# A change to a kernel

A Trainium2 kernel in raw Bass. Each change is traced through the code before it is run; then its result is given, and at the end why.

## The inputs

The reference program's inputs, by name, type and shape:

~~~text
L0_attn_x: float32 [4, 512, 128]
L0_attn_Wq: float32 [128, 128]
L0_attn_bq: float32 [128]
L0_attn_Wk: float32 [128, 128]
L0_attn_bk: float32 [128]
L0_attn_Wv: float32 [128, 256]
L0_attn_bv: float32 [256]
L0_attn_Wg: float32 [128, 256]
L0_attn_bg: float32 [256]
L0_attn_Wo: float32 [256, 128]
L0_attn_bo: float32 [128]
L0_ffn_wqkv: float32 [2, 128, 1536]
L0_ffn_q_scale: float32 [2, 64]
L0_ffn_k_scale: float32 [2, 64]
L0_ffn_wo: float32 [2, 512, 128]
L0_ffn_ln_g: float32 [2, 128]
L0_ffn_ln_b: float32 [2, 128]
L0_ffn_w1: float32 [2, 128, 682]
L0_ffn_b1: float32 [2, 682]
L0_ffn_w2: float32 [2, 341, 128]
L0_ffn_b2: float32 [2, 128]
L1_attn_Wk: float32 [128, 128]
L1_attn_Wq: float32 [128, 128]
L1_attn_Wv: float32 [128, 128]
L1_attn_Wo: float32 [128, 128]
L1_attn_bo: float32 [128]
L1_attn_kln_g: float32 [8]
L1_attn_kln_b: float32 [8]
L1_attn_qln_g: float32 [8]
L1_attn_qln_b: float32 [8]
L1_ffn_w1_w: float32 [512, 128]
L1_ffn_w1_s: float32 [512]
L1_ffn_w2_w: float32 [512, 128]
L1_ffn_w2_s: float32 [512]
L1_ffn_h1_w: float32 [512, 512]
L1_ffn_h1_s: float32 [512]
L1_ffn_h2_w: float32 [512, 512]
L1_ffn_h2_s: float32 [512]
L1_ffn_w3_w: float32 [128, 512]
L1_ffn_w3_s: float32 [128]
~~~

## The kernel

This version passes the check below. Parts that the changes do not touch are left out, as marked.

~~~python
from contextlib import ExitStack
import concourse.bass as bass
from concourse import mybir
ALU = mybir.AluOpType
ACT = mybir.ActivationFunctionType
F32 = mybir.dt.float32
F32R = mybir.dt.float32r
I32 = mybir.dt.int32
BF16 = mybir.dt.bfloat16
AX = mybir.AxisListType.X
P = 128
S = 512
NT = 4
G = 8
D = 128
H1, K1, V1 = 16, 8, 16
# ... lines 17 to 21 left out
def offsets(parts):
    at, out = 0, {}
    for name, width in parts:
        out[name] = (at, width)
        at += width
    return out, at
WEIGHTS, WEIGHTS_WIDTH = offsets(
# ... lines 29 to 31 left out
    + [("qkv3", 3 * D), ("wo3", D)]
    + [("f1", 512), ("f2", 512), ("h1", 2048), ("h2", 2048), ("w3", 4 * D), ("s4", 16)])
WEIGHT_CUTS = [0, WEIGHTS["wo1"][0], WEIGHTS["qkv2_0"][0], WEIGHTS["qkv2_1"][0], WEIGHTS["f1"][0], WEIGHTS_WIDTH]
ROWS, ROWS_WIDTH = offsets(
# ... lines 36 to 46 stand in the diff
    with ExitStack() as ctx:
        def sb(name, shape, dt=F32):
            return ctx.enter_context(nc.sbuf_tensor(name, shape, dt))
        def sem(name):
            return ctx.enter_context(nc.semaphore(name))
        W = sb("weights", [P, WEIGHTS_WIDTH])
        R = sb("rowconsts", [P, ROWS_WIDTH])
        C = sb("consts_sb", [P, CONSTS_WIDTH])
        xM = sb("x_tokens", [P, G, D])
        xi = sb("x_inner", [P, G, D])
        hT = sb("x_features", [P, 2, S + 1])
        table2 = sb("rotary2", [P, 2, 2, NT, 2, D2])
        band_bf = sb("band_bf", [P, 2, P], BF16)
        ident_bf = sb("ident_bf", [P, P], BF16)
        neghalf = sb("neghalf", [P, 1])
        stats = sb("bn", [P, 12])
        meanvar = sb("meanvar", [P, 4, 2])
        vareps = sb("vareps", [P, 4])
# ... lines 65 to 72 stand in the diff
        STAGING = 19600
        arena = sb("arena", [P, ARENA])
        def carve(sizes):
            offs, end = offsets(sizes)
            assert end <= ARENA, end
            return {k: arena[:, a:a + w] for k, (a, w) in offs.items()}
# ... lines 79 to 84 left out
        def c_(name):
            a, n = CONSTS[name]
            return C[:, a:a + n]
        ident = c_("ident")
        VW = H1 * (V1 + 1)
        a1 = carve([("qT", 2 * S), ("kT", 2 * S), ("scaled", 4 * S), ("v", G * VW), ("gate", G * 256),
                    ("kM", 2 * S), ("state", 2 * VW), ("statetmp", VW), ("on", 256), ("cen", 512), ("sq", 256),
# ... lines 92 to 135 left out
        PT3 = [a3[n].rearrange("p (h d) -> p h d", h=4) for n in ("PT0", "PT1", "PT2")]
# ... lines 137 to 146 left out
        mx3 = a3["mx"].rearrange("p (i t h) -> p i t h", i=2, t=NT)
        r3 = a3["r"].rearrange("p (t h) -> p t h", t=NT)
        a4 = carve([("h0", 2 * 4 * S), ("h1", 2 * 4 * S), ("silu", 1024), ("z", 256), ("t", 256)])
        h04 = a4["h0"].rearrange("p (b k s) -> p b k s", b=2, k=4)
        h14 = a4["h1"].rearrange("p (b k s) -> p b k s", b=2, k=4)
# ... lines 152 to 154 left out
        banks = ctx.enter_context(nc.psum_tensor("bank", [P, 8 * 512], F32))
        psum = [banks[:, 512 * i:512 * i + 512] for i in range(8)]
        def pair_view(i):
            return banks[:, 1024 * i:1024 * i + 1024].rearrange("p (h j) -> p h j", h=2)
# ... lines 159 to 163 left out
        masks_loaded = sem("masks_loaded")
# ... lines 165 to 169 left out
        def counter(name):
            s = sem(name)
            cleared.append(s)
            return s
# ... lines 174 to 189 left out
        (pads_ready, pe_hT, hT_ready, pe_q, pe_k, pe_v, sq_ready, ss_ready, rn_ready, qn_ready, swapped_ready,
         rot_ready, pe_qT, pe_kT, qT_ready, kz_ready, vA_ready, pe_S, smx_ready, P_ready, pe_PT,
         PT2_ready, pe_O, o_ready, pe_oT, oT_ready, pe_wo2, xa_ready, pe_hs, hs_kept, hn_ready, pe_wg, pe_wa, gel_ready,
         hh_ready, xb2_ready, pe_w2, xf_ready) = (counter(n) for n in (
# ... lines 194 to 198 left out
        vS_landed = [counter(f"vS_landed{i}") for i in range(4)]
        (strips_blank, centred3, pe_qkv3, cen3_ready, sq3_ready, ss3_read, v3_ready, scaled3, affine3, affine_step,
         strips_ready, pe_qS, pe_kS, qS_ready, kS_ready, pe_A, mx_ready, negmax_ready, pe_qS2, qS2_ready,
         pe_B, E_ready, pe_V, oS_ready, pe_oS, oN_ready, pe_oN, oNT_ready, pe_wo3, z3_ready) = (counter(n) for n in (
             "strips_blank", "centred3", "pe_qkv3", "cen3_ready", "sq3_ready", "ss3_read", "v3_ready", "scaled3",
             "affine3", "affine_step", "strips_ready", "pe_qS", "pe_kS", "qS_ready", "kS_ready", "pe_A", "mx_ready",
             "negmax_ready", "pe_qS2", "qS2_ready", "pe_B", "E_ready", "pe_V", "oS_ready", "pe_oS", "oN_ready",
# ... lines 206 to 211 stand in the diff
        place = {}
        last = [None] * 8
        turn = [0]
        def take(pe, key, until, bank=None):
            if bank is None:
# ... lines 217 to 220 left out
            last[bank] = until
            place[key] = bank
            return psum[bank]
        def held(key):
            return psum[place[key]]
# ... lines 226 to 231 left out
        def pair_end(eng, it):
            eng.drain().then_inc(arrived, 1)
            eng.wait_ge(go, it + 1)
# ... lines 235 to 261 stand in the diff
        for n in range(2 * G):
            total[n % 4] += 16
            vS_count[n] = total[n % 4]
# ... lines 265 to 267 left out
        LN1, LN2, LN3, LN4 = 0, 8, 32, 40
        def tile(t):
            return slice(1 + t * P, 1 + (t + 1) * P)
        block = ctx.enter_context(nc.Block())
        @block.tensor
        def _(pe):
            def transposes(bank, sources, n=None):
                for i, src in enumerate(sources):
                    mm = pe.transpose(bank[:, i * P:(i + 1) * P], src, ident)
                return mm
# ... lines 278 to 281 left out
            def retention():
# ... lines 283 to 300 left out
                def scores(g):
# ... lines 302 to 307 left out
                def outputs(g):
# ... lines 309 to 316 left out
                    for h in range(H1):
                        if h % 4 == 0:
                            pe.wait_ge(PT1_ready, 4 * g + h // 4 + 1)
                        mm = pe.matmul(bank[:, 17 * h:17 * h + 17], PT1[:, g % 2, h, :], v1[:, g, h, :],
                                       start=(t == 0 and h == 0), stop=(h == H1 - 1), skip_group_check=True)
                    mm.then_inc(pe_o1, 1)
# ... lines 323 to 328 left out
                def project(g):
# ... lines 330 to 335 left out
                    for k in range(2):
                        mm = pe.matmul(bank[:, 0:P], yT1[:, g % 2, k * P:(k + 1) * P],
                                       w_("wo1")[:, k * P:(k + 1) * P], start=(k == 0), stop=(k == 1))
                    mm.then_inc(pe_wo1, 1)
# ... lines 340 to 346 left out
            def window_layer(l):
                src = xM if l == 0 else xi
                for s in range(G + 5):
                    g = s
                    if g < G:
                        n = G * l + g
                        b, t = divmod(g, NT)
                        if t == 0:
# ... lines 355 to 360 left out
                            transposes(bank, [src[:, 4 * b + j, :] for j in range(NT)]).then_inc(pe_hT, 1)
                            pe.wait_ge(hT_ready, i + 1)
                        for j, (name, done, until) in enumerate((("q", pe_q, (swapped_ready, 2 * n + 1)),
# ... lines 364 to 366 left out
                            pe.matmul(bank[:], hT[:, b, t * P:(t + 1) * P], w_(f"qkv2_{l}")[:, 512 * j:512 * j + 512],
                                      start=True, stop=True).then_inc(done, 1)
                    g = s - 4
                    if 0 <= g < G:
# ... lines 371 to 373 left out
                        mm = pe.matmul(bank[:, 0:64], c_("shift"), xi[:, g, 64:P], start=True, stop=(g % NT == 0))
                        if g % NT:
                            mm = pe.matmul(bank[:, 0:64], c_("carry"), xi[:, g - 1, 64:P], start=False, stop=True)
                        mm.then_inc(pe_hs, 1)
# ... lines 378 to 394 left out
                    if 0 <= g < G:
# ... lines 396 to 398 left out
                        for c in range(2):
# ... lines 400 to 404 left out
                            for i in range(4):
                                h = 4 * c + i
                                for w in range(2):
                                    mm = pe.matmul(bank[64 * w:64 * w + 64, i * P:(i + 1) * P],
# ... lines 409 to 411 left out
                            mm.then_inc(pe_S, 1)
# ... lines 413 to 420 left out
                    if 0 <= g < G:
# ... lines 422 to 424 left out
                        for c in range(2):
                            pe.wait_ge(PT2_ready, 2 * n + c + 1)
                            bank = take(pe, ("O", n, c), [(o_ready, 2 * n + c + 1)])
                            for i in range(4):
                                h = 4 * c + i
                                for w, v in ((0, vS2), (1, vA2)):
                                    mm = pe.matmul(bank[64 * w:64 * w + 64, 65 * i:65 * i + 65],
                                                   PT2[:, g % 2, h, 64 * w:64 * w + 64], v[:, n % 4, h, :],
                                                   start=True, stop=True)
                            mm.then_inc(pe_O, 1)
                    g = s - 3
                    if 0 <= g < G:
# ... lines 437 to 439 left out
                        for k in range(4):
                            mm = pe.matmul(bank[:, 0:P], oT2[:, g % 2, k, :],
                                           w_(f"wo2_{l}")[:, k * P:(k + 1) * P], start=(k == 0), stop=(k == 3))
                        mm.then_inc(pe_wo2, 1)
# ... lines 444 to 447 left out
            def gelu_layer(l):
                for kb in range(3):
                    widen(l, 1, kb)
                for g in range(G):
# ... lines 452 to 456 left out
                    for kb, K in enumerate(KB):
                        mm = pe.matmul(bank[:, 0:P], hh2[0:K, b, kb, t * P:(t + 1) * P],
                                       w_(f"w2_{l}")[0:K, kb * P:(kb + 1) * P], start=(kb == 0), stop=(kb == 2))
                    mm.then_inc(pe_w2, 1)
            def widen(l, b, kb):
                i, K = 3 * (2 * l + b) + kb, KB[kb]
                pe.wait_ge(hT_ready, 4 * l + 2 + b + 1)
                for name, at, done, until in (("wg", HID, pe_wg, gel_ready), ("wa", 0, pe_wa, hh_ready)):
                    bank = take(pe, (name, i), [(until, i + 1)])
                    pe.matmul(bank[0:K, :], w_(f"w1_{l}")[:, at + kb * P:at + kb * P + K],
                              hT[:, b, 1:S + 1], start=True, stop=True).then_inc(done, 1)
            def normed(l, g):
# ... lines 469 to 474 left out
                mm = pe.transpose(held(("hT", i))[:, t * P:(t + 1) * P], hn2[:, g % 2, :], ident)
                mm.then_inc(pe_hT, 1)
            def causal():
# ... lines 478 to 487 left out
                def strip_sources(src, u):
                    b, quad = divmod(u, 4)
                    return [src[:, 4 * b + t, 4 * quad:4 * quad + 4, :].rearrange("p h r -> p (h r)")
# ... lines 491 to 495 left out
                def k_strips(u):
                    bank = take(pe, ("kS", u), [(kS_ready, u + 1)], bank=6)
                    transposes(bank, strip_sources(KS, u)).then_inc(pe_kS, 1)
                def shifted_strips(u):
                    pe.wait_ge(negmax_ready, u + 1)
                    bank = take(pe, ("qS2", u), [(qS2_ready, u + 1)], bank=6)
                    transposes(bank, strip_sources(QS, u)).then_inc(pe_qS2, 1)
                def next_pair(key, until):
                    i = filled[0] % 3
                    filled[0] += 1
                    for n in range(2):
# ... lines 507 to 553 stand in the diff
                                           PT3[group][:, h, at:at + (NT - t) * P],
                                           start=(t == 0), stop=(t == 2), skip_group_check=True)
                    mm.then_inc(pe_V, 1)
                def head_outputs(u):
                    bank = take(pe, ("oS", u), [(oN_ready, u + 1)], bank=6)
                    pe.wait_ge(oS_ready, u + 1)
                    transposes(bank, [oS3[:, t * P:(t + 1) * P] for t in range(NT)]).then_inc(pe_oS, 1)
# ... lines 561 to 565 left out
                def finish(g, bank):
                    b, t = divmod(g, NT)
                    pe.wait_ge(oNT_ready, b + 1)
                    bank = take(pe, ("wo3", g), [(z3_ready, g + 1)], bank=bank)
                    pe.matmul(bank[:, 0:P], hT[:, b, tile(t)], w_("wo3"), start=True, stop=True).then_inc(pe_wo3, 1)
                pe.wait_ge(centred3, 1)
                features3(0)
                pe.wait_ge(xT_ready, 3)
                for g in range(NT):
                    project(g, g)
# ... lines 576 to 596 stand in the diff
                        k_strips(K_AT[f])
                    if f == GATHER_AT:
                        gather(0)
                    if f in FINISH_AT:
                        finish(FINISH_AT[f], 6)
                gather(1)
                for g in range(NT, G):
                    finish(g, g - NT)
            def mlp():
                for b in range(2):
                    features(4 + b, b, xM_ready, 2 * G + NT * (b + 1))
                for b in range(2):
                    pe.wait_ge(xT_ready, 4 + b + 1)
                    for k in range(4):
                        i = 4 * b + k
                        for name, done, until in (("f1", pe_f1, silu_ready), ("f2", pe_f2, h0_ready)):
# ... lines 613 to 621 stand in the diff
                            mm = pe.matmul(bank[:], w_(name)[:, 512 * c + k * P:512 * c + (k + 1) * P],
                                           src[:, b, c, :], start=(c == 0), stop=(c == 3))
                        mm.then_inc(done, 1)
                def narrow(b):
                    pe.wait_ge(h2_ready, 4 * (b + 1))
                    for t in range(NT):
                        g = NT * b + t
                        bank = take(pe, ("w3", g), [(z4_scaled, g + 1)])
                        for c in range(4):
                            mm = pe.matmul(bank[:, 0:P], h04[:, b, c, t * P:(t + 1) * P],
# ... lines 632 to 642 stand in the diff
                retention()
                retention_end(pe)
                pe.wait_ge(consts_loaded[2], 16)
# ... lines 646 to 659 left out
        def _(dve):
            steps = [0]
            def link(ins):
                steps[0] += 1
                ins.then_inc(dve_step, 1)
# ... lines 665 to 675 left out
            def retention():
                dve.memset(v1[:, :, :, V1:V1 + 1], 1.0).then_inc(ones_ready, 1)
# ... lines 678 to 698 left out
                def masked(g):
                    if g >= 2:
                        dve.wait_ge(pe_o1, g - 1)
                    for c in range(4):
                        dve.wait_ge(pe_sc, 4 * g + c + 1)
                        dve.tensor_tensor(PT1[:, g % 2, 4 * c:4 * c + 4, :],
                                          held(("sc", g, c))[:].rearrange("p (h j) -> p h j", h=4),
                                          c_("causal1").unsqueeze(1).to_broadcast([P, 4, P]), ALU.mult)\
                            .then_inc(PT1_ready, 1)
# ... lines 708 to 716 left out
                        dve.scalar_tensor_tensor(out=state[:, b, :], in0=state[:, b, :], scalar=c_("chunkdecay"),
                                                 in1=tmp, op0=ALU.mult, op1=ALU.add).then_inc(state_ready, 1)
# ... lines 719 to 776 left out
            def tables():
# ... lines 778 to 785 left out
                for l in range(2):
                    gains = r_(f"qs{l}").rearrange("p (k d) -> p k d", k=4)
                    for k in range(4):
                        ins = dve.tensor_tensor(table2[:, l, k % 2, :, k // 2, :], rot2[:, k, :, :],
                                                gains[:, k:k + 1, :].to_broadcast([P, NT, D2]), ALU.mult)
                ins.then_inc(tables_ready, 1)
# ... lines 792 to 798 left out
            def window_layer(l):
                src = xM if l == 0 else xi
# ... lines 801 to 817 left out
                for s in range(G + 5):
# ... lines 819 to 848 left out
                    if 0 <= g < G:
# ... lines 850 to 852 left out
                        for c in range(2):
                            dve.wait_ge(pe_S, 2 * n + c + 1)
                            scores = held(("S", n, c))[:].rearrange("p (h j) -> p h j", h=4)
# ... lines 856 to 915 left out
            def causal():
# ... lines 917 to 922 left out
                def roots():
                    v, y = a3["z"][:, 0:128], a3["rs"]
                    half, t = a3["z"][:, 128:256], a3["t"]
                    link(dve.tensor_single_scalar(y.bitcast(I32), v.bitcast(I32), 1, ALU.arith_shift_right))
# ... lines 927 to 933 stand in the diff
                def scale(g):
                    dve.wait_ge(cen3_ready, g + 1)
                    n, flat = cen3[:, g % NT], cen3[:, g % NT].rearrange("p h d -> p (h d)")
                    ins = dve.tensor_tensor(n, n, rs3[:, g % NT, :].unsqueeze(2).to_broadcast([P, 32, D3]), ALU.mult)
                    if g < NT:
                        link(ins)
                        link(dve.tensor_tensor(flat, flat, gb3[:, 0:256], ALU.mult))
                        dve.tensor_tensor(flat, flat, gb3[:, 256:512], ALU.add).then_inc(affine3, 1)
                    else:
                        ins.then_inc(scaled3, 1)
# ... lines 944 to 950 left out
                        .then_inc(strips_ready, 1)
                def maxima(f):
                    u, group, p = fill_of(f)
# ... lines 954 to 960 stand in the diff
                    b, quad = divmod(u, 4)
                    dve.wait_ge(mx_ready, NF * (u + 1))
                    mx = mx3[:, u % 2]
# ... lines 964 to 979 left out
                def finish(g):
                    dve.wait_ge(pe_wo3, g + 1)
                    dve.wait_ge(xb3_ready, 1)
                    if g >= 2:
                        dve.wait_ge(xM_ready, 2 * G + g - 1)
                    dve.tensor_tensor(z3[:, g % 2, :], held(("wo3", g))[:, 0:P], xi[:, g, :], ALU.add)\
                        .then_inc(z3_ready, 1)
                    dve.wait_ge(z3_ready, g + 1)
                    norm_stats(LN3 + g, [z3[:, g % 2, :]])
                    if g >= 1:
                        norm_apply(LN3 + g - 1, xM[:, g - 1, :], z3[:, (g - 1) % 2, :]).then_inc(xM_ready, 1)
                for g in range(NT):
                    stats3(g)
                roots()
                for g in range(NT):
                    scale(g)
# ... lines 996 to 1002 stand in the diff
                    if f in STATS_AT:
                        stats3(STATS_AT[f])
                        if STATS_AT[f] == G - 1:
                            roots()
                    if f in SCALE_AT:
# ... lines 1008 to 1017 stand in the diff
            def mlp():
                for i in range(2 * 4):
                    b, k = divmod(i, 4)
                    dve.wait_ge(silu_ready, i + 1)
                    dve.wait_ge(pe_f2, i + 1)
                    dve.scalar_tensor_tensor(out=h04[:, b, k, :], in0=held(("f2", i))[:],
                                             scalar=w_("s4")[:, 4 + k:5 + k], in1=silu4[:, i % 2, :],
                                             op0=ALU.mult, op1=ALU.mult).then_inc(h0_ready, 1)
# ... lines 1026 to 1052 left out
        def _(act):
            def evac(dst, src):
                return act.activation(dst, src, ACT.Copy)
            def features(c, b):
                act.wait_ge(pe_xT, c + 1)
                evac(hT[:, b, 1:S + 1], held(("xT", c))[:]).then_inc(xT_ready, 1)
            def retention():
# ... lines 1060 to 1068 left out
                def expand(g):
# ... lines 1070 to 1072 left out
                    for h in range(H1):
                        if h % 4 == 0 and g >= 2:
                            act.wait_ge(pe_sc, 4 * (g - 2) + h // 4 + 1)
                        ins = act.activation(qx1[g % 2][:, h, :], qT1[:, b, t * P:(t + 1) * P], ACT.Copy,
                                             scale=c_("headmask")[:, h:h + 1])
                        if h % 4 == 3:
                            ins.then_inc(qx_ready, 1)
                expand(0)
                expand(1)
                for s in range(G + 3):
                    if s >= 3:
# ... lines 1084 to 1087 left out
                        evac(yT1[:, g % 2, :], held(("yT", g))[:, 0:256]).then_inc(yT_ready, 1)
                    if s + 2 < G:
                        expand(s + 2)
            def window_layer(l):
                for s in range(G + 3):
# ... lines 1093 to 1095 left out
                    if g < G:
                        n = G * l + g
                        b, t = divmod(g, NT)
                        if t == 0:
# ... lines 1100 to 1102 left out
                            evac(hT[64:P, b, 1:S + 1], held(("hT", i))[64:P, :]).then_inc(hT_ready, 1)
                        if n:
                            act.wait_ge(ss_ready, n)
                        for j, (name, done) in enumerate((("q", pe_q), ("k", pe_k))):
                            act.wait_ge(done, n + 1)
# ... lines 1108 to 1110 left out
                    if 0 <= g < G:
# ... lines 1112 to 1115 left out
                        evac(qT2[:, g % 2].rearrange("p m d -> p (m d)"), held(("qT", n))[:]).then_inc(qT_ready, 1)
                        act.wait_ge(pe_kT, n + 1)
                        src = held(("kT", n))[:].rearrange("p (m d) -> p m d", m=4)
                        if n:
                            act.wait_ge(pe_S, 2 * n)
                        for half in range(2):
                            rows = slice(64 * half, 64 * half + 64)
                            ins = evac(kz[rows, g % 2, half:H2:2, 64:192], src[rows, :, :])
                            if g % NT < NT - 1:
                                ins = evac(kz[rows, (g + 1) % 2, half:H2:2, 0:64], src[rows, :, 64:P])
                        ins.then_inc(kz_ready, 1)
# ... lines 1127 to 1144 left out
                    if 0 <= g < G:
# ... lines 1146 to 1149 left out
                        evac(oT2[:, g % 2].rearrange("p m d -> p (m d)"), held(("oT", n))[:]).then_inc(oT_ready, 1)
# ... lines 1151 to 1155 left out
            def normed_features(l, b):
                i = 4 * l + 2 + b
                act.wait_ge(pe_hT, (2 + G) * l + 2 + NT * (b + 1))
                act.activation(hT[:, b, 1:S + 1], held(("hT", i))[:], ACT.Identity,
                               bias=w_(f"ln2_{l}")[:, 1:2], scale=w_(f"ln2_{l}")[:, 0:1]).then_inc(hT_ready, 1)
            def gelu_layer(l):
                for b in range(2):
                    for kb, K in enumerate(KB):
# ... lines 1164 to 1169 left out
                        act.activation(gel2[0:K, i % 2, :], held(("wg", i))[0:K, :], ACT.Gelu,
                                       bias=w_(f"b1_{l}")[0:K, 3 + kb:4 + kb], scale=1.0).then_inc(gel_ready, 1)
            def causal():
                def projected(g):
                    act.wait_ge(pe_qkv3, g + 1)
                    bank = held(("qkv3", g))
                    if g >= NT:
                        act.wait_ge(strips_ready, g - NT + 1)
                    evac(cen3[:, g % NT].rearrange("p h d -> p (h d)"), bank[:, 0:256]).then_inc(cen3_ready, 1)
                    if g >= 2:
                        act.wait_ge(ss3_read, g - 1)
                    act.activation(sq3[:, g % 2].rearrange("p h d -> p (h d)"), bank[:, 0:256], ACT.Square)\
                        .then_inc(sq3_ready, 1)
                    evac(vp[:, g, :, 0:D3], bank[:, 256:384].rearrange("p (h d) -> p h d", h=H3))\
                        .then_inc(v3_ready, 1)
                def place_high(g):
                    act.wait_ge(affine3, g + 1)
                    n = cen3[:, g % NT]
                    evac(QS[:, g, :, 0:8].bitcast(F32R), n[:, 0:16, :])
                    evac(QS[:, g, :, 8:16].bitcast(F32R), n[:, 0:16, :])
                    evac(KS[:, g, :, 0:8].bitcast(F32R), n[:, 16:32, :])
                    evac(KS[:, g, :, 16:24].bitcast(F32R), n[:, 16:32, :]).then_inc(hi_placed, 1)
                def gather(b):
                    act.wait_ge(pe_oN, b + 1)
                    evac(hT[:, b, 1:S + 1], held(("oN", b))[:]).then_inc(oNT_ready, 1)
                def q_strips(u):
                    act.wait_ge(pe_qS, u + 1)
                    if u >= 2:
                        act.wait_ge(pe_A, NF * (u - 1))
                    evac(qS[:, u % 2, :], held(("qS", u))[:]).then_inc(qS_ready, 1)
                def k_strips(u):
# ... lines 1201 to 1207 stand in the diff
                        act.wait_ge(pe_B, NF * (u - 1))
                    evac(qS2[:, u % 2, :], held(("qS2", u))[:]).then_inc(qS2_ready, 1)
                def weights(f):
                    u, group, p = fill_of(f)
                    act.wait_ge(pe_B, f + 1)
# ... lines 1213 to 1219 stand in the diff
                    if u:
                        act.wait_ge(pe_oS, u)
                    evac(oS3, psum[7][:]).then_inc(oS_ready, 1)
                features(2, 0)
                act.wait_ge(strips_blank, 2)
                for g in range(NT):
                    projected(g)
                for g in range(NT):
                    place_high(g)
                q_strips(0)
                k_strips(0)
# ... lines 1231 to 1250 stand in the diff
            def mlp():
                for b in range(2):
                    features(4 + b, b)
                for i in range(2 * 4):
                    act.wait_ge(pe_f1, i + 1)
                    if i >= 2:
                        act.wait_ge(h0_ready, i - 1)
                    act.activation(silu4[:, i % 2, :], held(("f1", i))[:], ACT.Silu,
                                   scale=w_("s4")[:, i % 4:i % 4 + 1]).then_inc(silu_ready, 1)
                for name, dst, done, ready, at in (("h1", h14, pe_h1, h1_ready, 8), ("h2", h04, pe_h2, h2_ready, 12)):
                    for i in range(2 * 4):
                        b, k = divmod(i, 4)
                        act.wait_ge(done, i + 1)
                        act.activation(dst[:, b, k, :], held((name, i))[:], ACT.Gelu,
                                       scale=w_("s4")[:, at + k:at + k + 1]).then_inc(ready, 1)
            act.dma_start(W[:, 0:WEIGHT_CUTS[1]], wts[:, 0:WEIGHT_CUTS[1]]).then_inc(loaded[0], 16)
            act.dma_start(C[:, CONST_CUTS[1]:CONST_CUTS[2]], consts[:, CONST_CUTS[1]:CONST_CUTS[2]])\
# ... lines 1268 to 1282 left out
        def _(pool):
            def root(k):
                pool.wait_ge(var_ready, k + 1)
                pool.tensor_tensor(rstd[:, k % 4:k % 4 + 1], vareps[:, k % 4:k % 4 + 1], neghalf[:], ALU.pow)\
                    .then_inc(rstd_ready, 1)
            def retention():
# ... lines 1289 to 1297 left out
                for s in range(G + 4):
                    g = s
                    if g < G:
# ... lines 1301 to 1308 left out
                        pool.tensor_tensor(grstd1[:, g % 2, :], gvar1[:, g % 2, :],
                                           neghalf[:].to_broadcast([P, H1]), ALU.pow).then_inc(grstd_ready, 1)
# ... lines 1311 to 1327 left out
            def gelu_layer(l):
# ... lines 1329 to 1331 left out
                ins = pool.tensor_tensor(xi[:], xi[:], r_(f"b2_{l}").unsqueeze(1).to_broadcast([P, G, D]), ALU.add)
                if l == 0:
                    ins.then_inc(xb2_ready, 1)
                else:
                    ins.then_inc(pool_step, 1)
# ... lines 1337 to 1344 left out
                    for g in range(G):
                        root(LN2 + 2 * G + g)
            def causal():
# ... lines 1348 to 1363 stand in the diff
            with pool.Fori(0, 2) as it:
                retention()
                retention_end(pool)
# ... lines 1367 to 1376 left out
                for g in range(G):
                    root(LN4 + g)
                pair_end(pool, it)
        @block.sync
        def _(sp):
# ... lines 1382 to 1394 stand in the diff
                .then_inc(rows_loaded[1], 16)
            for i in range(2, 5):
                sp.dma_start(W[:, WEIGHT_CUTS[i]:WEIGHT_CUTS[i + 1]], wts[:, WEIGHT_CUTS[i]:WEIGHT_CUTS[i + 1]])\
                    .then_inc(loaded[i], 16)
            with sp.Fori(0, 2) as it:
                sp.wait_ge(pads_ready, 1)
                for l in range(2):
                    for g in range(G):
                        n = G * l + g
                        sp.wait_ge(vA_ready, n + 1)
                        if n >= 4:
                            sp.wait_ge(pe_O, 2 * (n - 3))
                        sp.dma_start(vS2[64:P, n % 4, :, :], vA2[0:64, n % 4, :, :]).then_inc(vS_landed[n % 4], 16)
                        if g % NT < NT - 1:
                            if n >= 3:
                                sp.wait_ge(pe_O, 2 * (n - 2))
                            sp.dma_start(vS2[0:64, (n + 1) % 4, :, :], vA2[64:P, n % 4, :, :])\
                                .then_inc(vS_landed[(n + 1) % 4], 16)
                for g in range(G):
                    b, t = divmod(g, NT)
                    sp.wait_ge(out_ready, g + 1)
                    sp.dma_start(out[2 * it + b].rearrange("(t p) d -> p t d", p=P)[:, t, :], xi[:, g, :])\
                        .then_inc(stored, 16)
                for b in range(2):
                    sp.dma_start(xM[:, 4 * b:4 * b + 4, :], x[2 + b].rearrange("(t p) d -> p t d", p=P)).then_inc(x_next, 16)
                sp.wait_ge(stored, 16 * G)
                sp.wait_ge(x_next, 32)
                sp.wait_ge(arrived, 4 * (it + 1))
                sp.sem_inc(settle)
                for s in cleared:
                    sp.sem_clear(s)
                sp.drain().then_inc(go, 1)
def _layout(inp):
# ... lines 1428 to 1437 left out
        return np.stack(vs, axis=1)
# ... lines 1439 to 1459 left out
    r = {"bvg1": np.concatenate([f["L0_attn_bv"], f["L0_attn_bg"]]), "bo1": f["L0_attn_bo"],
         "b2_0": f["L0_ffn_b2"][0], "b2_1": f["L0_ffn_b2"][1], "bo3": f["L1_attn_bo"], "s3": f["L1_ffn_w3_s"],
         "g3": np.concatenate([np.tile(f["L1_attn_qln_g"], H3), np.tile(f["L1_attn_kln_g"], H3)]),
         "b3": np.concatenate([np.tile(f["L1_attn_qln_b"], H3), np.tile(f["L1_attn_kln_b"], H3)])}
# ... lines 1464 to 1466 left out
    rows = np.ascontiguousarray(np.concatenate([r[n] for n in ROWS])[None, :])
    i = np.arange(P)
    pos = np.arange(S)
    f32 = np.float32
    c = {"ident": np.eye(P)}
    angle = np.repeat((1.0 / 10000.0 ** np.linspace(0.0, 1.0, K1 // 2, dtype=f32)).astype(f32), 2)
    turn = (pos[:, None].astype(f32) * angle[None, :]).astype(f32).astype(np.float64)
    gamma = 1.0 - 2.0 ** (-5.0 - np.arange(H1))
# ... lines 1475 to 1478 left out
    sign = np.where(np.arange(K1) % 2 == 0, -1.0, 1.0)
    straight, swapped = np.cos(turn).T, (np.sin(turn) * sign).T
    c["rot1"] = np.concatenate([(d[:, None, :] * m[None, :, :]).reshape(D, S)
                                for d, m in ((qdecay, straight), (qdecay, swapped),
                                             (kdecay, straight), (kdecay, swapped))], 1)
    head = i // K1
    c["headmask"] = head[:, None] == np.arange(H1)[None, :]
# ... lines 1486 to 1491 stand in the diff
    fr = (pos[:, None].astype(f32) * inv[None, :]).astype(f32).astype(np.float64)
    fr = np.concatenate([fr, fr], 1)
    base = (half + 0.4 * D2) / (1.4 * D2)
    scale = base[None, :].astype(np.float64) ** ((pos - S // 2) / float(WIN // 2))[:, None]
    scale = np.concatenate([scale, scale], 1)
    sgn = np.where(np.arange(D2) < D2 // 2, -1.0, 1.0)
    tabs = [np.cos(fr) * scale * 8.0, np.sin(fr) * sgn * scale * 8.0, np.cos(fr) / scale, np.sin(fr) * sgn / scale]
    c["rot2"] = np.stack([t.reshape(NT, P, D2).transpose(1, 0, 2) for t in tabs], 1)
    q_, k_ = i[:, None] % WIN, i[None, :]
    allowed = (k_ >= q_) & (k_ <= q_ + WIN)
    c["band"] = np.where(allowed, 0.0, -1e30)
    c["band_first"] = np.where(allowed & ((i[:, None] >= WIN) | (k_ >= WIN)), 0.0, -1e30)
# ... lines 1504 to 1510 stand in the diff
    from concourse.bass_utils import run_bass_kernel_spmd
    arrays = _layout(inputs)
    nc = bacc.Bacc("TRN2", target_bir_lowering=False, num_devices=1)
    args = [nc.dram_tensor(f"{n}_dram", a.shape, F32, kind="ExternalInput").ap() for n, a in arrays.items()]
    out = nc.dram_tensor("out_dram", arrays["x"].shape, F32, kind="ExternalOutput").ap()
    build(nc, *args, out)
    r = run_bass_kernel_spmd(nc, [{f"{n}_dram": a for n, a in arrays.items()}], core_ids=[0])
    return r.results[0]["out_dram"]
~~~

## The check

Each version is built for the chip and then run in the instruction-level simulator with its race detector on. The run must end, and the outputs must be finite and agree with the reference within bounds. A version can fail by a data race, a semaphore race, a deadlock, NaN or inf, wrong values, a read of memory that it has not written, or a refusal by the build. The simulator fills memory that was never written with NaN and refuses most reads of bytes that still belong to an earlier tile. The race detector takes semaphore waits and drains, with what follows from them, as order. Queue order serves between TensorE's matmuls and transposes, except in the row-tile case below; on another engine it does not order a compute instruction's write after an earlier compute instruction's read, whatever the distance. It also counts as data races, when nothing orders them, two engines on one PSUM bank and 32-partition quadrant, reads included; two matmuls from different row tiles of one tiling mode into one bank and quadrant; and two Pool instructions in which different Q7 cores both read or both write the same 16 partitions, the cores being counted from each operand's start partition. A wait on an engine's compute instruction covers its earlier compute instructions. Most reads of SBUF or PSUM bytes last written under another tensor's name are refused, padding included.

## Change 1, to the kernel above

~~~diff
--- before.py
+++ after.py
@@ -36,11 +36,11 @@
     [("bvg1", 512), ("bo1", D), ("b2_0", D), ("b2_1", D), ("bo3", D), ("s3", D),
      ("g3", 256), ("b3", 256), ("qs0", 256), ("qs1", 256)])
 CONSTS, CONSTS_WIDTH = offsets(
-    [("ident", 128), ("rot1", 4 * S), ("headmask", H1), ("statemask", H1 * (V1 + 1)), ("chunkdecay", 1),
+    [("ident", 128), ("rot1", 4 * S), ("headmask", H1), ("statemask", H1 * (V1 + 1)), ("chunkdecay", 1), ("parity", 2),
      ("causal1", 128), ("band_first", 128), ("band", 128),
      ("rot2", NT * 4 * D2),
      ("shift", 128), ("carry", 128)])
-MASKS_WIDTH = 2 * P
+MASKS_WIDTH = P
 CONST_CUTS = [0, CONSTS["rot1"][0], CONSTS["band_first"][0], CONSTS_WIDTH]
 ROW_CUTS = [0, ROWS["b2_0"][0], ROWS_WIDTH]
 def build(nc, x, wts, rows, consts, out):
@@ -65,8 +65,8 @@
         rstd = sb("rstd", [P, 4])
         qS = sb("q_strips", [P, 2, S], F32R)
         qS2 = sb("q_strips_shifted", [P, 2, S], F32R)
-        kS = sb("k_strips", [P, 3, S], F32R)
-        masks_bf = sb("masks_bf", [P, 2, P], BF16)
+        kS = sb("k_strips", [P, 3, 2, S], F32R)
+        later_bf = sb("later_bf", [P, P], BF16)
         gb3 = sb("gain_bias3", [P, 512])
         neg3 = sb("negmax3", [P, 16], F32R)
         ARENA = 21200
@@ -206,6 +206,7 @@
              "pe_oN", "oNT_ready", "pe_wo3", "z3_ready"))
         xb3_ready = counter("xb3_ready")
         hi_placed = counter("hi_placed")
+        kept3 = counter("kept3")
         (pe_f1, pe_f2, silu_ready, h0_ready, pe_h1, h1_ready, pe_h2, h2_ready, pe_w3, z4_scaled, out_ready) = (
             counter(n) for n in ("pe_f1", "pe_f2", "silu_ready", "h0_ready", "pe_h1", "h1_ready", "pe_h2",
                                  "h2_ready", "pe_w3", "z4_scaled", "out_ready"))
@@ -235,27 +236,29 @@
             eng.sem_inc(settle)
         A_GROUPS = [[(3, 0)], [(0, 0), (2, P)], [(1, 0)]]
         B_GROUPS = [[(0, 0)], [(1, 0), (3, 3 * P)], [(2, 0)]]
-        NF = 6
-        LAST = NF * G
+        NG = 3
+        NF = 2 * NG
+        FILLS = NF * G
+        LAG = NF + 2
         def fill_of(f):
             return f // NF, f % NF // 2, f % 2
         def b_fill_at(f):
-            i = f - NF - 2
-            return i if 0 <= i < LAST else None
+            i = f - LAG
+            return i if 0 <= i < FILLS else None
         Q2_AT = {NF * (u + 1) + 1: u for u in range(G)}
         Q_AT = {NF * u + 3: u + 1 for u in range(G - 1)}
-        K_AT = {NF * u + 4: u + 1 for u in range(G - 1)}
-        V_AT = {NF * (u + 1) + 2 + 2 * i + 1 + 2: (u, i) for u in range(G) for i in range(3)}
-        OUT_AT = {NF * (u + 1) + 10: u for u in range(G)}
-        HEADS_AT = {NF * (u + 1) + 11: u for u in range(G)}
-        WEIGHTED_AT = {NF * (u + 1) + 12: u for u in range(G)}
-        PROJECT_AT = {1: 4, 2: 5, 5: 6, 6: 7}
-        STATS_AT = {2: 4, 3: 5, 6: 6, 7: 7}
+        K_AT = {NF * u + 5: u + 1 for u in range(G - 1)}
+        V_AT = {NF * (u + 2) + 2 * i: (u, i) for u in range(G) for i in range(NG)}
+        OUT_AT = {NF * (u + 2) + 5: u for u in range(G)}
+        HEADS_AT = {NF * (u + 3): u for u in range(G)}
+        WEIGHTED_AT = HEADS_AT
+        PROJECT_AT = {0: 4, 2: 5, 4: 6, 6: 7}
+        STATS_AT = {f + 1: g for f, g in PROJECT_AT.items()}
         SCALE_AT = {9: 4, 10: 5, 11: 6, 12: 7}
-        HIGH_AT = {10: 4, 11: 5, 12: 6, 13: 7}
-        LOW_AT = {12: 4, 13: 5, 14: 6, 15: 7}
-        GATHER_AT = NF * 6 + 2
-        FINISH_AT = {NF * 7: 0, NF * 7 + 2: 1, NF * 7 + 3: 2, NF * 7 + 4: 3}
+        HIGH_AT = {11: 4, 12: 5, 13: 6, 14: 7}
+        LOW_AT = {13: 4, 14: 5, 15: 6, 16: 7}
+        GATHER_AT = NF * 6 + 3
+        FINISH_AT = {GATHER_AT + 1 + 2 * g: g for g in range(NT)}
         FINISHED_AT = {f + 1: g for f, g in FINISH_AT.items()}
         END = max(WEIGHTED_AT) + 1
         vS_count, total = {}, [0] * 4
@@ -507,47 +510,43 @@
                         take(pe, (key, n), until, bank=2 * i + n)
                     place[key] = i
                     return i
-                def masked(bank, col, table):
-                    return pe.matmul(bank[:, col:col + P], ident_bf[:], masks_bf[:, table, :],
+                def masked(bank, col):
+                    return pe.matmul(bank[:, col:col + P], ident_bf[:], later_bf[:],
                                      start=False, stop=True, skip_group_check=True)
-                def fill_a(f):
+                def first_pass(f):
                     u, group, p = fill_of(f)
                     if f % NF == 0:
                         pe.wait_ge(qS_ready, u + 1)
                         pe.wait_ge(kS_ready, u + 1)
                     i = next_pair(("A", f), [(mx_ready, f + 1)])
-                    for n in range(2):
-                        h = 2 * p + n
-                        rows = slice(32 * h, 32 * h + 32)
-                        for t, at in A_GROUPS[group]:
+                    for t, at in A_GROUPS[group]:
+                        for n in range(2):
+                            rows = slice(64 * n, 64 * n + 64)
                             pe.matmul(psum[2 * i + n][:, at:at + (t + 1) * P], qS[rows, u % 2, t * P:(t + 1) * P],
-                                      kS[rows, u % 3, 0:(t + 1) * P], start=(at == 0), stop=False,
+                                      kS[rows, u % 3, p, 0:(t + 1) * P], start=(at == 0), stop=False,
                                       skip_group_check=True)
                     for n in range(2):
                         for t, at in A_GROUPS[group]:
-                            mm = masked(psum[2 * i + n], at + t * P, 0)
+                            mm = masked(psum[2 * i + n], at + t * P)
                     mm.then_inc(pe_A, 1)
-                def fill_b(f):
+                def second_pass(f):
                     u, group, p = fill_of(f)
                     if f % NF == 0:
                         pe.wait_ge(qS2_ready, u + 1)
                     i = next_pair(("B", f), [(E_ready, f + 1)])
-                    for n in range(2):
-                        h = 2 * p + n
-                        rows = slice(32 * h, 32 * h + 32)
-                        for t, at in B_GROUPS[group]:
-                            pe.matmul(psum[2 * i + n][:, at:at + (NT - t) * P], kS[rows, u % 3, t * P:(t + 1) * P],
-                                      qS2[rows, u % 2, t * P:S], start=(at == 0), stop=False, skip_group_check=True)
-                    for n in range(2):
-                        for t, at in B_GROUPS[group]:
-                            mm = masked(psum[2 * i + n], at, 1)
+                    for t, at in B_GROUPS[group]:
+                        for n in range(2):
+                            rows = slice(64 * n, 64 * n + 64)
+                            mm = pe.matmul(psum[2 * i + n][:, at:at + (NT - t) * P],
+                                           kS[rows, u % 3, p, t * P:(t + 1) * P], qS2[rows, u % 2, t * P:S],
+                                           start=(at == 0), stop=True, skip_group_check=True)
                     mm.then_inc(pe_B, 1)
                 def values(u, group):
                     b, quad = divmod(u, 4)
                     if group == 0:
                         take(pe, ("o3", u), [(oS_ready, u + 1)], bank=7)
                         pe.wait_ge(v3_ready, NT * (b + 1))
-                    pe.wait_ge(E_ready, NF * u + 2 * group + 2)
+                    pe.wait_ge(kept3, NF * u + 2 * group + 2)
                     for t, at in B_GROUPS[group]:
                         for h in range(4):
                             mm = pe.matmul(psum[7][32 * h:32 * h + 32, t * P:S], vp[:, 4 * b + t, 4 * quad + h, :],
@@ -576,21 +575,21 @@
                 q_strips(0)
                 k_strips(0)
                 for f in range(END):
-                    if f < LAST:
-                        fill_a(f)
+                    if f < FILLS:
+                        first_pass(f)
                     if f == 0:
                         features3(1)
                     if f in PROJECT_AT:
                         pe.wait_ge(xT_ready, 4)
                         project(PROJECT_AT[f], 6)
-                    if f in Q2_AT:
-                        shifted_strips(Q2_AT[f])
-                    if b_fill_at(f) is not None:
-                        fill_b(b_fill_at(f))
                     if f in V_AT:
                         values(*V_AT[f])
                     if f in HEADS_AT:
                         head_outputs(HEADS_AT[f])
+                    if b_fill_at(f) is not None:
+                        second_pass(b_fill_at(f))
+                    if f in Q2_AT:
+                        shifted_strips(Q2_AT[f])
                     if f in Q_AT:
                         q_strips(Q_AT[f])
                     if f in K_AT:
@@ -613,9 +612,9 @@
                             bank = take(pe, (name, i), [(until, i + 1)])
                             pe.matmul(bank[:], w_(name)[:, k * P:(k + 1) * P], hT[:, b, 1:S + 1],
                                       start=True, stop=True).then_inc(done, 1)
-                def hidden(name, src, have, done, until, b):
+                def wide(name, src, have, done, until, b, ks):
                     pe.wait_ge(have, 4 * (b + 1))
-                    for k in range(4):
+                    for k in ks:
                         i = 4 * b + k
                         bank = take(pe, (name, i), [(until, i + 1)])
                         for c in range(4):
@@ -632,11 +631,11 @@
                                            w_("w3")[:, c * P:(c + 1) * P], start=(c == 0), stop=(c == 3))
                         mm.then_inc(pe_w3, 1)
                 for b in range(2):
-                    hidden("h1", h04, h0_ready, pe_h1, h1_ready, b)
-                for b in range(2):
-                    hidden("h2", h14, h1_ready, pe_h2, h2_ready, b)
-                    if b == 1:
-                        narrow(0)
+                    wide("h1", h04, h0_ready, pe_h1, h1_ready, b, range(4))
+                wide("h2", h14, h1_ready, pe_h2, h2_ready, 0, range(4))
+                wide("h2", h14, h1_ready, pe_h2, h2_ready, 1, range(0, 2))
+                narrow(0)
+                wide("h2", h14, h1_ready, pe_h2, h2_ready, 1, range(2, 4))
                 narrow(1)
             pe.wait_ge(consts_loaded[0], 16)
             with pe.Fori(0, 2) as it:
@@ -927,7 +926,7 @@
                     link(dve.tensor_scalar(y.bitcast(I32), y.bitcast(I32), -1.0, float(0x5F3759DF),
                                            ALU.mult, ALU.add))
                     link(dve.tensor_scalar(half, v, -0.5, None, ALU.mult))
-                    for _ in range(4):
+                    for _ in range(3):
                         link(dve.tensor_tensor(t, y, y, ALU.mult))
                         link(dve.tensor_tensor(t, t, half, ALU.mult))
                         link(dve.scalar_tensor_tensor(out=y, in0=t, scalar=1.5, in1=y, op0=ALU.add, op1=ALU.mult))
@@ -954,7 +953,7 @@
                     dve.wait_ge(pe_A, f + 1)
                     scores = pair_view(place["A", f])
                     for t, at in A_GROUPS[group]:
-                        ins = dve.tensor_reduce(mx3[:, u % 2, t, 2 * p:2 * p + 2], scores[:, :, at:at + (t + 1) * P],
+                        ins = dve.tensor_reduce(mx3[:, u % 2, t, p:4:2], scores[:, :, at:at + (t + 1) * P],
                                                 AX, ALU.max)
                     ins.then_inc(mx_ready, 1)
                 def negated(u):
@@ -996,7 +995,7 @@
                 for g in range(NT):
                     low(g)
                 for f in range(END):
-                    if f < LAST:
+                    if f < FILLS:
                         maxima(f)
                         if f % NF == NF - 1:
                             negated(f // NF)
@@ -1008,10 +1007,10 @@
                         scale(SCALE_AT[f])
                     if f in LOW_AT:
                         low(LOW_AT[f])
+                    if f in FINISHED_AT:
+                        finish(FINISHED_AT[f])
                     if f in WEIGHTED_AT:
                         weighted(WEIGHTED_AT[f])
-                    if f in FINISHED_AT:
-                        finish(FINISHED_AT[f])
                 for g in range(NT, G):
                     finish(g)
                 norm_apply(LN3 + G - 1, xM[:, G - 1, :], z3[:, (G - 1) % 2, :]).then_inc(xM_ready, 1)
@@ -1201,7 +1200,10 @@
                     act.wait_ge(pe_kS, u + 1)
                     if u >= 3:
                         act.wait_ge(pe_B, NF * (u - 2))
-                    evac(kS[:, u % 3, :], held(("kS", u))[:]).then_inc(kS_ready, 1)
+                    for parity in range(2):
+                        ins = act.activation(kS[:, u % 3, parity, :], held(("kS", u))[:], ACT.Copy,
+                                             scale=c_("parity")[:, parity:parity + 1])
+                    ins.then_inc(kS_ready, 1)
                 def shifted_strips(u):
                     act.wait_ge(pe_qS2, u + 1)
                     if u >= 2:
@@ -1213,7 +1215,7 @@
                     if u:
                         act.wait_ge(pe_V, 3 * (u - 1) + group + 1)
                     wide = 512 if group < 2 else 256
-                    act.activation(PT3[group][:, 2 * p:2 * p + 2, 0:wide], pair_view(place["B", f])[:, :, 0:wide],
+                    act.activation(PT3[group][:, p:4:2, 0:wide], pair_view(place["B", f])[:, :, 0:wide],
                                    ACT.Exp).then_inc(E_ready, 1)
                 def head_outputs(u):
                     act.wait_ge(pe_V, 3 * (u + 1))
@@ -1231,20 +1233,20 @@
                 for f in range(END):
                     if f == 0:
                         features(3, 1)
-                    if f in STATS_AT:
-                        projected(STATS_AT[f])
+                    if f in PROJECT_AT:
+                        projected(PROJECT_AT[f])
                     if f in HIGH_AT:
                         place_high(HIGH_AT[f])
+                    if b_fill_at(f) is not None:
+                        weights(b_fill_at(f))
                     if f in Q2_AT:
                         shifted_strips(Q2_AT[f])
-                    if b_fill_at(f) is not None:
-                        weights(b_fill_at(f))
-                    if f in OUT_AT:
-                        head_outputs(OUT_AT[f])
                     if f in Q_AT:
                         q_strips(Q_AT[f])
                     if f in K_AT:
                         k_strips(K_AT[f])
+                    if f in OUT_AT:
+                        head_outputs(OUT_AT[f])
                     if f == GATHER_AT:
                         gather(0)
                 gather(1)
@@ -1348,16 +1350,31 @@
                 pool.wait_ge(xM_ready, 2 * G)
                 pool.tensor_tensor(xi[:], xM[:], r_("bo3").unsqueeze(1).to_broadcast([P, G, D]), ALU.add)\
                     .then_inc(xb3_ready, 1)
-                for g in range(NT, G):
+                def affine(g):
                     pool.wait_ge(scaled3, g - NT + 1)
                     flat = cen3[:, g % NT].rearrange("p h d -> p (h d)")
                     pool.tensor_tensor(flat, flat, gb3[:, 0:256], ALU.mult).then_inc(affine_step, 1)
                     pool.wait_ge(affine_step, g - NT + 1)
                     pool.tensor_tensor(flat, flat, gb3[:, 256:512], ALU.add).then_inc(affine3, 1)
-                for g in range(G):
+                def keep(f):
+                    u, group, p = fill_of(f)
+                    pool.wait_ge(E_ready, f + 1)
+                    for t, at in B_GROUPS[group]:
+                        diagonal = PT3[group][:, p:4:2, at:at + P]
+                        ins = pool.affine_select(out=diagonal, in_=diagonal, pattern=[[0, 2], [1, P]],
+                                                 compare_op=ALU.is_ge, fill=0.0, base=0, channel_multiplier=-1)
+                    ins.then_inc(kept3, 1)
+                for f in range(END):
+                    if f in SCALE_AT:
+                        affine(SCALE_AT[f])
+                    if b_fill_at(f) is not None:
+                        keep(b_fill_at(f))
+                    if f in FINISHED_AT:
+                        root(LN3 + FINISHED_AT[f])
+                for g in range(NT, G):
                     root(LN3 + g)
             pool.wait_ge(masks_loaded, 16)
-            pool.tensor_copy(masks_bf[:].rearrange("p k j -> p (k j)"),
+            pool.tensor_copy(later_bf[:],
                              arena[:, STAGING:STAGING + MASKS_WIDTH]).then_inc(masks_ready, 1)
             pool.wait_ge(zeros_ready, 1)
             pool.wait_ge(rows_loaded[0], 16)
@@ -1382,13 +1399,13 @@
             sp.dma_start(C[:, 0:CONST_CUTS[1]], consts[:, 0:CONST_CUTS[1]]).then_inc(consts_loaded[0], 16)
             for b in range(2):
                 sp.dma_start(xM[:, 4 * b:4 * b + 4, :], x[b].rearrange("(t p) d -> p t d", p=P)).then_inc(x_first[b], 16)
+            sp.dma_start(arena[:, STAGING:STAGING + MASKS_WIDTH], consts[:, CONSTS_WIDTH:]).then_inc(masks_loaded, 16)
             sp.dma_start(R[:, 0:ROW_CUTS[1]], rows[:, 0:ROW_CUTS[1]].to_broadcast([P, ROW_CUTS[1]]))\
                 .then_inc(rows_loaded[0], 16)
             sp.dma_start(W[:, WEIGHT_CUTS[1]:WEIGHT_CUTS[2]], wts[:, WEIGHT_CUTS[1]:WEIGHT_CUTS[2]]).then_inc(loaded[1], 16)
             sp.wait_ge(x_first[1], 16)
             sp.wait_ge(loaded[0], 16)
             sp.wait_ge(consts_loaded[1], 16)
-            sp.dma_start(arena[:, STAGING:STAGING + MASKS_WIDTH], consts[:, CONSTS_WIDTH:]).then_inc(masks_loaded, 16)
             sp.dma_start(C[:, CONST_CUTS[2]:CONST_CUTS[3]], consts[:, CONST_CUTS[2]:CONST_CUTS[3]])\
                 .then_inc(consts_loaded[2], 16)
             sp.dma_start(R[:, ROW_CUTS[1]:], rows[:, ROW_CUTS[1]:].to_broadcast([P, ROWS_WIDTH - ROW_CUTS[1]]))\
@@ -1486,6 +1503,7 @@
     chunk = gamma[head] ** P
     c["statemask"] = np.repeat(c["headmask"], V1 + 1, axis=1) * chunk[:, None]
     c["chunkdecay"] = chunk[:, None]
+    c["parity"] = i[:, None] // 32 % 2 == np.arange(2)[None, :]
     c["causal1"] = i[:, None] <= i[None, :]
     half = np.arange(0, D2, 2, dtype=f32)
     inv = (1.0 / 10000.0 ** (half / f32(D2))).astype(f32)
@@ -1504,7 +1522,7 @@
     later = np.where(i[None, :] > i[:, None], -1e30, 0.0)
     c["shift"] = i[None, :] == i[:, None] + 1
     c["carry"] = (i[:, None] == P - 1) & (i[None, :] == 0)
-    consts = np.ascontiguousarray(np.concatenate([c[n].reshape(P, -1) for n in CONSTS] + [later, later.T], 1).astype(f32))
+    consts = np.ascontiguousarray(np.concatenate([c[n].reshape(P, -1) for n in CONSTS] + [later], 1).astype(f32))
     return {"x": np.ascontiguousarray(f["L0_attn_x"]), "wts": wts, "rows": rows, "consts": consts}
 def kernel(**inputs):
     import concourse.bacc as bacc
~~~

### Trace

1. The hunks, in the diff's order.
- Constants: `parity` (2 columns) joins C; MASKS_WIDTH goes from 256 to 128.
- Buffers: kS gains a dimension of 2; masks_bf becomes later_bf. Semaphore `kept3` is new.
- Schedule tables: NG, FILLS, LAG and most *_AT are restated.
- PE causal: fills use 64-row tiles, the second pass has no mask matmul, values wait on kept3, and the loop order moves.
- PE mlp: `wide` with ks; narrow(0) moves between k=1 and k=2 of h2, b=1.
- DVE: 3 Newton steps, maxima to `p:4:2`, finish before weighted.
- ACT: k_strips writes two parity copies, exp writes `p:4:2`, the order moves.
- Pool: affine, keep and root run in one f loop. SP: the masks DMA moves earlier. Host: parity, and one mask table.

2. Does the head mapping hold? Rows 64n..64n+63 carry heads 2n and 2n+1, 32 rows each. `kS[rows, u % 3, p, ...]` holds K scaled by `i // 32 % 2 == p`, so only head 2n+p survives, and the other rows of q meet zeros. Results for n=0,1 are heads p and p+2. `mx3[:, u % 2, t, p:4:2]` and `PT3[group][:, p:4:2, 0:wide]` select exactly those. The shifted max rows are also filtered by parity. The values are right.

3. Are bank and row-tile rules kept? n=0 writes bank 2i, n=1 writes bank 2i+1, so the two row tiles never share a bank. A mask matmul is full-height, in another mode. In the second pass, group 1: t=1 at 0..383 with start=True clears the bits of the bank; t=3 at 384..511 with start=False finds them clear and overwrites. Group 0 fills 512, group 2 fills 256, the exact widths exp reads. `mm.then_inc(pe_B, 1)` is on the last matmul and, matmuls completing in order, covers both banks.

4. Does the removed mask come back correctly? Partition is key k, column is query q. `affine_select` computes q - k (pattern step 1, channel_multiplier -1) and keeps it where it is at least 0, else fill 0.0. That is causal for each diagonal block: at=0 for t=0,1,2 and at=384 for t=3. Could exp overflow before selection? Normed 8-wide heads give modest scores. The operand is SBUF f32 [P,2,128], and pattern [[0,2],[1,128]] matches.

5. Who orders the PT bytes? ACT writes and raises E_ready f+1; Pool waits `E_ready, f + 1`, selects, and raises kept3 once per fill; PE waits `kept3, NF * u + 2 * group + 2`. u=0: 2, 4, 6; u=3, group 1: 22, which is keep(21); u=7, group 2: 48. The next exp of a group waits pe_V `3 * (u - 1) + group + 1`, and PE got there only after kept3, so the Pool write and PE read are both covered. Group 1's two selects touch disjoint columns, and every Pool operand starts at partition 0.

6. Can the pair rotation lock? A(f) with f>=10 reuses the pair of B(f-10), done by ACT at iteration f-2. B(k), at f=k+8, reuses that of A(k+7), reduced by DVE at f-1. values(0,i) stand at 12, 14, 16, while keeps 0..5 stand at 8..13. exp of (u,g) is at 6u+8+2g+p and needs values(u-1,g) at 6u+6+2g. For u=7, values are at 54, 56, 58, ACT's output at 59, heads at 60, END=61.

7. Bank 6, first trips. PE: project(4) at 0, project(5) at 2, q(1) at 3, project(6) at 4, k(1) at 5, project(7) at 6, shifted(0) at 7. ACT handles each in the same iteration. projected(6) needs ss3_read 5, from stats3(4) at DVE 1. shifted(0) needs negmax_ready 1, from DVE 5. How `project` waits on its bank is left out, but `take` carries the last reader's condition. Second pass 0 at f=8 follows shifted(0).

8. Middle: does head output block anything? At f=18 PE runs values(1,0), which needs oS_ready 1 from ACT 17, then heads(0). At 19 shifted(2) needs oN_ready 1, from DVE's weighted(0) at 18, whose maxima(18) needs only first_pass(18), already issued. This advances.

9. The finishing stretch. GATHER_AT=39, after q(7) in PE and ACT alike; weighted(3) is at 36. finish(0) is at PE 40, DVE 41. k(7) at PE 41 waits z3_ready 1, which needs maxima(41), and first_pass(41) precedes k(7). At 42: heads(4), then finish(1), which waits oN_ready 5 from DVE 42. At 43 shifted(6) waits z3_ready 2, from DVE 43 after first_pass(43). finish(2) and finish(3) are at 44 and 46. heads(5) at 48 waits z3_ready 4, from DVE 47.

10. Can Pool's single queue close a cycle? Roots stand at 41, 43, 45, 47 and need DVE's same iteration; norm_apply of root 0 is at DVE 43. keep(33) before that root needs ACT 41. PE at f needs keeps only to f-3. affine(4..7) at 9..12 need scale at DVE 9..12, and place_high at 11..14 follows; low at 13..16 follows that. No wait points forward.

11. kS reuse: k_strips(3) at f=17 overwrites slot 0 after `pe_B` 6, reached at PE 13. Only the second activation carries kS_ready, and it covers the first. The parity column lies between rot1 and band_first, the same DMA as headmask, which ACT reads in retention. A per-partition scale is legal there.

12. Three Newton steps: an error near 3.4 % falls to about 0.17 %, then 5e-6, then below fp32 rounding. The result stays accurate.

13. Mask staging: the DMA width is 128, equal to the host's single `later`; Pool waits masks_loaded 16. No removed SP wait ordered the old write after an on-chip write. Some of the arena's other early writers are left out.

14. Space: kS grows by 6144 bytes, masks shrink by 256. Printed tensors with a guess for the weight lines left out come near 209,000 of about 212,800 bytes, so an exact total cannot be formed; this remains a small risk.

15. mlp: h2 b=1 k=0,1, narrow(0) on h2_ready 4, then k=2,3. Indices i=4b+k still cover 0..7 in ACT's order, and z4_scaled depends only on earlier pe_w3. Banks free up.

16. Weighing: no fault was found on the printed lines. The riskiest new access is Pool's in-place select on PT3, closed by `pe.wait_ge(kept3, NF * u + 2 * group + 2)` together with ACT's pe_V wait. Residual risk is space and the lines left out. The forecast is that the version should pass.

Verdict before the run: it passes the check (chance of passing: 84 in 100).

### Result

The version passed the check. It also gave the right result on a Trainium2 chip.

## Why change 1 passed

A near version deadlocked:

~~~text
DeadlockException: Deadlock detected!
simulate(): machine quiescent with 33 timeline(s) still parked — deadlock:
  core 0 I-2414: parked on SemWait { wait: SyncWait { sync_type: semaphore, id: 222, ant_name: Some("oN_ready"), wait_mode: sem_ge_imm, wait_value: Some(1), wait_reg: None }, receive_overhead_ns: 29 }
  core 0 I-4920: parked on SemWait { wait: SyncWait { sync_type: semaphore, id: 212, ant_name: Some("pe_A"), wait_mode: sem_ge_imm, wait_value: Some(21), wait_reg: None }, receive_overhead_ns: 7 }
[cut]
~~~

From that version to this one:

~~~diff
--- before.py
+++ after.py
@@ -251,6 +251,6 @@
         V_AT = {NF * (u + 2) + 2 * i: (u, i) for u in range(G) for i in range(NG)}
         OUT_AT = {NF * (u + 2) + 5: u for u in range(G)}
-        HEADS_AT = {NF * (u + 3) + 1: u for u in range(G)}
-        WEIGHTED_AT = {f + 1: u for f, u in HEADS_AT.items()}
+        HEADS_AT = {NF * (u + 3): u for u in range(G)}
+        WEIGHTED_AT = HEADS_AT
         PROJECT_AT = {0: 4, 2: 5, 4: 6, 6: 7}
         STATS_AT = {f + 1: g for f, g in PROJECT_AT.items()}
~~~

The easiest place to break was bank 6 around a head output. `head_outputs(u)` takes it with `[(oN_ready, u + 1)]`, so PE's next bank 6 user must wait for DVE's `weighted(u)`.

Here `HEADS_AT = {NF * (u + 3): u for u in range(G)}` puts head 0 at f=18, and `WEIGHTED_AT = HEADS_AT` puts `weighted(0)` there too. DVE reaches it after `maxima(18)`, which waits for pe_A 19. PE issued `first_pass(18)` before `head_outputs(0)`, so that wait is met. `shifted_strips(2)` at f=19 then gets oN_ready 1.

The near version had heads at 19 and weighted at 20. PE at 19 ran `head_outputs(0)`, then `shifted_strips(2)` parked on oN_ready 1. DVE's `weighted(0)` stood behind `maxima(20)`, which needs pe_A 21 from `first_pass(20)`, queued behind the parked strips. The message names exactly `oN_ready` 1 and `pe_A` 21. The body of `take` is left out, but that wait fits its arguments.

The deciding rule comes from the code: what frees a bank must not need a fill queued behind the PE instruction that waits for it. The message confirms it. The near version was not run on a chip; the same two waits would hang there.

The trace in hindsight. Step 8 decided it: it names oN_ready 1, `weighted(0)` at 18 and `first_pass(18)` already issued, the very cycle the near version closed. Step 9 repeats the check for bank 6 at 40 to 48.

Step 6 is false in part: "B(k), at f=k+8, reuses that of A(k+7)". With three pairs in rotation, B(0) reuses A(6)'s pair; once the A fills end at 47, B(40) reuses B(38)'s and B(42) reuses B(39)'s. All of these are released earlier, so nothing breaks.

Steps 7 and 13 leaned on left-out lines, and step 14 on a guess of the weight widths. The pass settles that space doubt.

To carry over. When a software-pipelined schedule over in-order queues is shifted, check for each shared PSUM bank that the release its next user waits for does not sit behind a wait for a fill queued after that user.
